# Four conditioned phases: Mamba, quantised feed-forward, attention, and normalised linear layer

A Trainium2 kernel in raw Bass, and a series of changes to it. Each change is traced through the code, then its result is given.

Each phase runs over four batches and begins with `Cond`, which handles a batch as four channel tiles of 512 columns. Sync loads a tile into `f`, vector clamps it into `ek` and `e`, scalar takes exponentials, gpsimd forms products, and vector runs two backward and two forward decay scans. gpsimd then adds `e` and `ve` to the backward sums, vector adds the two directions, scalar inverts the denominator by Ln and Exp, and vector multiplies the result into `cin`, which TensorE consumes. The nine regions of `work` have two slots each, or one in `attn_phase`, and tile j uses slot `j % self.slots`. Counting semaphores shared by all phases order these steps, with per-batch offsets such as `n * 12` for `products` and `order`.

## The inputs

The reference program's inputs, by name, type and shape:

~~~text
x: float32 [4, 512, 512]
fside_BxSxS_0: float32 [4, 512, 512]
cond_512: float32 [4, 128]
L0_cond_w: float32 [512]
L0_cond_u: float32 [512]
L0_attn_in_proj_w: float32 [2368, 512]
L0_attn_conv_w: float32 [1280, 4]
L0_attn_dt_bias: float32 [64]
L0_attn_A_log: float32 [64]
L0_attn_D: float32 [64]
L0_attn_norm_w: float32 [1024]
L0_attn_out_proj_w: float32 [512, 1024]
L0_cond2_w: float32 [512]
L0_cond2_u: float32 [512]
L0_ffn_w1: float32 [2048, 512]
L0_ffn_w2: float32 [512, 2048]
L1_cond_w: float32 [512]
L1_cond_u: float32 [512]
L1_attn_Wq: float32 [512, 2048]
L1_attn_Wk: float32 [512, 512]
L1_attn_Wv: float32 [512, 512]
L1_attn_Wo: float32 [2048, 512]
L1_cond2_w: float32 [512]
L1_cond2_u: float32 [512]
L1_ffn_W: float32 [512, 512]
L1_ffn_ln_w: float32 [512]
L1_ffn_ln_b: float32 [512]
~~~

## The kernel

This version passes the check below. Parts that the changes do not touch are left out, as marked.

~~~python
from contextlib import ExitStack
import numpy as np
import concourse.bass as bass
from concourse import mybir
F32 = mybir.dt.float32
BF16 = mybir.dt.bfloat16
ALU = mybir.AluOpType
ACT = mybir.ActivationFunctionType
AX = mybir.AxisListType
P = 128
B, S, C = 4, 512, 512
CT = C // P
TT = S // P
HID, STATE, HEADS, CONV, CHUNK = 1024, 128, 64, 4, 64
HP = HID // HEADS
HT = HID // P
HPT = P // HP
NCH = S // CHUNK
INNER = 4 * C
QH, KVH, HD = 32, 8, 64
QT = QH * HD // P
ROUND = 12582912.0
BIG = 1.0e30
EXP_LN = "natural_log_exp_and_others"
def apart(eng, k):
    eng.sem_inc(k.apart[eng.engine], 1)
class Link:
    def __init__(self, eng, sem, per, start):
        self.eng, self.sem, self.per, self.start, self.n = eng, sem, per, start, 0
    def __call__(self, ins):
        self.n += 1
        ins.then_inc(self.sem, 1)
        self.eng.wait_ge(self.sem, self.start + self.n)
    def close(self):
        assert self.n == self.per, (self.sem, self.n, self.per)
class Cond:
    def __init__(self, nc, work, cin, setup, which):
        self.nc, self.setup, self.which, self.cin = nc, setup, which, cin
        self.slots = r = work.shape[1] // 9
        self.f, self.ek, self.e, self.ekv, self.ve, self.nf, self.nb, self.df, self.db = (
            work[:, r * i:r * i + r, :] for i in range(9))
        self.past = B * (which - setup.first)
        (self.x_landed, self.clamped, self.exps, self.products, self.scanned, self.sums, self.den_ready, self.inverse,
         self.sigmoid, self.ready, self.order, self.ln_done, *self.f_landed) = setup.cond_sems
    def sync(self, sp, b, x_dram, f_dram):
        n = b + self.past
        sp.dma_start(self.cin[:, :, :], x_dram[b, :, :].rearrange("(j p) t -> p j t", p=P)).then_inc(self.x_landed, 16)
        for j in range(CT):
            if j >= self.slots:
                sp.wait_ge(self.products, n * 12 + 3 * (j - self.slots + 1))
                apart(sp, self.setup)
                sp.wait_ge(self.clamped, n * 8 + 2 * (j - self.slots + 1))
                apart(sp, self.setup)
            sp.dma_start(self.f[:, j % self.slots, :], f_dram[b, j * P:(j + 1) * P, :]).then_inc(self.f_landed[j % 2], 16)
    def scalar(self, act, b):
        nc, n = self.nc, b + self.past
        act.wait_ge(self.x_landed, n * 16 + 16)
        nc.scalar.activation(self.cin[:, :, :], self.cin[:, :, :], ACT.Sigmoid).then_inc(self.sigmoid, 1)
        nc.scalar.preload_act_table_set(EXP_LN)
        def exps(j):
            q = j % self.slots
            act.wait_ge(self.clamped, n * 8 + 2 * j + 2)
            nc.scalar.activation(self.ek[:, q, :], self.ek[:, q, :], ACT.Exp).then_inc(self.exps, 1)
            yield
            nc.scalar.activation(self.e[:, q, :], self.e[:, q, :], ACT.Exp).then_inc(self.exps, 1)
            yield
        def inverse(j):
            q = j % self.slots
            act.wait_ge(self.den_ready, n * 4 + j + 1)
            nc.scalar.activation(self.df[:, q, :], self.df[:, q, :], ACT.Ln).then_inc(self.ln_done, 1)
            yield
            act.wait_ge(self.ln_done, n * 4 + j + 1)
            nc.scalar.activation(self.df[:, q, :], self.df[:, q, :], ACT.Exp, scale=-1.0).then_inc(self.inverse, 1)
            yield
        lag = self.slots - 1
        for j in range(CT + lag):
            if j < CT:
                yield from exps(j)
            if j >= lag:
                yield from inverse(j - lag)
    def gpsimd(self, pool, b):
        nc, n = self.nc, b + self.past
        def products(j):
            q = j % self.slots
            pool.wait_ge(self.exps, n * 8 + 2 * j + 2)
            pool.wait_ge(self.f_landed[j % 2], n * 32 + 16 * (j // 2) + 16)
            nc.gpsimd.tensor_tensor(self.ekv[:, q, :], self.ek[:, q, :], self.f[:, q, :], ALU.mult).then_inc(self.products, 1)
            yield
            nc.gpsimd.tensor_tensor(self.e[:, q, :], self.e[:, q, :], self.ek[:, q, :], ALU.subtract).then_inc(self.products, 1)
            yield
            pool.wait_ge(self.products, n * 12 + 3 * j + 2)
            nc.gpsimd.tensor_tensor(self.ve[:, q, :], self.e[:, q, :], self.f[:, q, :], ALU.mult).then_inc(self.products, 1)
            yield
        def sums(j):
            q = j % self.slots
            pool.wait_ge(self.scanned, n * 16 + 4 * j + 4)
            nc.gpsimd.tensor_tensor(self.db[:, q, :], self.db[:, q, :], self.e[:, q, :], ALU.add).then_inc(self.sums, 1)
            yield
            nc.gpsimd.tensor_tensor(self.nb[:, q, :], self.nb[:, q, :], self.ve[:, q, :], ALU.add).then_inc(self.sums, 1)
            yield
        lag = self.slots - 1
        for j in range(CT + lag):
            if j < CT:
                yield from products(j)
            if j >= lag:
                yield from sums(j - lag)
    def vector(self, v, b):
        nc, setup, w, n = self.nc, self.setup, self.which, b + self.past
        one = bass.ds(b, 1) if not isinstance(b, int) else slice(b, b + 1)
        def clamp(j):
            q = j % self.slots
            v.wait_ge(self.f_landed[j % 2], n * 32 + 16 * (j // 2) + 16)
            if j >= self.slots:
                v.wait_ge(self.sums, n * 8 + 2 * (j - self.slots) + 2)
            nc.vector.tensor_scalar(self.ek[:, q, :], self.f[:, q, :], 30.0, None, ALU.min).then_inc(self.clamped, 1)
            nc.vector.tensor_scalar(self.e[:, q, :], self.f[:, q, :], setup.u[:, w, j:j + 1], 30.0, ALU.add, ALU.min).then_inc(self.clamped, 1)
        def finish(j):
            q = j % self.slots
            v.wait_ge(self.inverse, n * 4 + j + 1)
            nc.vector.scalar_tensor_tensor(out=self.nf[:, q, :], in0=self.nf[:, q, :], scalar=setup.gain[:, one],
                                           in1=self.df[:, q, :], op0=ALU.mult, op1=ALU.mult).then_inc(self.order, 1)
            yield
            v.wait_ge(self.order, n * 12 + 3 * j + 3)
            v.wait_ge(self.sigmoid, n + 1)
            nc.vector.tensor_tensor(self.cin[:, j, :], self.nf[:, q, :], self.cin[:, j, :], ALU.mult).then_inc(self.ready, 1)
            yield
        def scan(j, out, x, back):
            q = j % self.slots
            decay = setup.decay[:, w, j, one].broadcast_to([P, S])
            way = slice(None, None, -1) if back else slice(None)
            nc.vector.tensor_tensor_scan(out[:, q, way], decay, x[:, q, way], 0.0, ALU.mult, ALU.add).then_inc(self.scanned, 1)
        def sums(j):
            q = j % self.slots
            v.wait_ge(self.sums, n * 8 + 2 * j + 2)
            v.wait_ge(self.scanned, n * 16 + 4 * j + 4)
            nc.vector.tensor_tensor(self.df[:, q, :], self.df[:, q, :], self.db[:, q, :], ALU.add).then_inc(self.order, 1)
            yield
            nc.vector.tensor_tensor(self.nf[:, q, :], self.nf[:, q, :], self.nb[:, q, :], ALU.add).then_inc(self.order, 1)
            v.wait_ge(self.order, n * 12 + 3 * j + 2)
            nc.vector.tensor_scalar(self.df[:, q, :], self.df[:, q, :], 1e-8, None, ALU.max).then_inc(self.den_ready, 1)
            yield
        def middle(j):
            v.wait_ge(self.exps, n * 8 + 2 * j + 2)
            scan(j, self.db, self.ek, True)
            yield
            v.wait_ge(self.products, n * 12 + 3 * j + 3)
            scan(j, self.nb, self.ekv, True)
            yield
            scan(j, self.df, self.ek, False)
            yield
            scan(j, self.nf, self.ekv, False)
            yield
            yield from sums(j)
        if self.slots == 1:
            for j in range(CT):
                clamp(j)
                yield
                yield from middle(j)
                yield from finish(j)
        else:
            for j in range(CT + 2):
                if j < CT:
                    clamp(j)
                    yield
                if j >= 2:
                    yield from finish(j - 2)
                if 1 <= j <= CT:
                    yield from middle(j - 1)
def whole(part):
    for _ in part:
        pass
def passes(eng, body):
    with eng.Fori(0, B - 1) as b:
        body(b, True)
    body(B - 1, False)
class Consts:
    pass
def setup_phase(nc, ctx, a):
    k = Consts()
    k.apart = {e.engine: ctx.enter_context(nc.semaphore(f"apart_{n}"))
               for n, e in (("sync", nc.sync), ("tensor", nc.tensor), ("gpsimd", nc.gpsimd))}
    k.cond_sems = [ctx.enter_context(nc.semaphore(f"cond_{n}")) for n in (
        "x_landed clamped exps products scanned sums den_ready inverse sigmoid ready order ln_done f_landed0 f_landed1").split()]
    k.ident = ctx.enter_context(nc.sbuf_tensor("ident", [P, P], F32))
    k.identb = ctx.enter_context(nc.sbuf_tensor("identb", [P, P], BF16))
    k.ones = ctx.enter_context(nc.sbuf_tensor("ones", [P, P], F32))
    k.u = ctx.enter_context(nc.sbuf_tensor("u", [P, 4, CT], F32))
    k.decay = ctx.enter_context(nc.sbuf_tensor("decay", [P, 4, CT, B], F32))
    k.gain = ctx.enter_context(nc.sbuf_tensor("gain", [P, B], F32))
    with ExitStack() as c:
        w = c.enter_context(nc.sbuf_tensor("w", [P, 4 * CT], F32))
        cond = c.enter_context(nc.sbuf_tensor("condT", [P, B], F32))
        tf = c.enter_context(nc.sbuf_tensor("tf", [P, B], F32))
        half = c.enter_context(nc.sbuf_tensor("half", [P, B], F32))
        ps = c.enter_context(nc.psum_tensor("tf_ps", [P, B], F32))
        landed, ones, summed, sig, dec, done, first = (c.enter_context(nc.semaphore(f"setup_{n}"))
# ... lines 197 to 199 left out
            def _(sp):
                sp.dma_start(w[:, :], a["wT"]).then_inc(landed, 16)
                sp.dma_start(k.u[:, :, :], a["uT"]).then_inc(landed, 16)
                sp.dma_start(cond[:, :], a["condT"]).then_inc(landed, 16)
                sp.dma_start(k.ident[:, :], a["ident"]).then_inc(landed, 16)
                sp.dma_start(k.identb[:, :], a["identb"]).then_inc(landed, 16)
            @block.tensor
            def _(pe):
                pe.wait_ge(landed, 80)
                pe.wait_ge(ones, 1)
                nc.tensor.matmul(ps[:, :], k.ones[:, :], cond[:, :], start=True, stop=True).then_inc(summed, 1)
            @block.scalar
            def _(act):
                act.wait_ge(landed, 80)
                nc.scalar.activation(w[:, :], w[:, :], ACT.Exp).then_inc(dec, 1)
                act.wait_ge(dec, 1)
                nc.scalar.activation(w[:, :], w[:, :], ACT.Exp, scale=-1.0).then_inc(dec, 1)
                act.wait_ge(summed, 1)
                nc.scalar.activation(tf[:, :], ps[:, :], ACT.Sigmoid).then_inc(sig, 1)
            @block.vector
            def _(v):
                nc.vector.memset(k.ones[:, :], 1.0).then_inc(ones, 1)
                v.wait_ge(sig, 1)
                nc.vector.tensor_scalar(k.gain[:, :], tf[:, :], 0.2, 0.8, ALU.mult, ALU.add).then_inc(first, 1)
                nc.vector.tensor_scalar(half[:, :], tf[:, :], 0.5, 0.5, ALU.mult, ALU.add).then_inc(first, 1)
                v.wait_ge(first, 2)
                v.wait_ge(dec, 2)
                nc.vector.tensor_tensor(k.decay[:, :, :, :].rearrange("p w j b -> p (w j) b"),
                                        w[:, :].unsqueeze(2).broadcast_to([P, 4 * CT, B]),
                                        half[:, :].unsqueeze(1).broadcast_to([P, 4 * CT, B]), ALU.mult).then_inc(done, 1)
                v.wait_ge(done, 1)
    return k
def mamba_phase(nc, a, k, x_in, x_out):
    with ExitStack() as c:
        def sb(n, shape, dt=F32):
            return c.enter_context(nc.sbuf_tensor("m_" + n, shape, dt))
        def sem(n):
            return c.enter_context(nc.semaphore("m_" + n))
# ... lines 238 to 249 left out
        i64 = sb("i64", [HEADS, HEADS])
        cin = sb("cin", [P, CT, S])
        xc = sb("xc", [P, 10, S])
        xeo = sb("xeo", [P, 2, 2, TT, P])
        y = sb("y", [P, HT, S])
        xdec = y[:, :, :].rearrange("p m (t e) -> p (m t) e", t=TT)
        btok = sb("btok", [P, TT, 2, STATE])
        rows = sb("rows", [3 * NCH, HEADS * CHUNK], BF16)
        work = sb("work", [P, 18, S])
        prev = work[:, 0:14, :].rearrange("p (n h) e -> p n (h e)", h=2)
        dt_v, dt_e, dt_u, dt_l, dt_t, dA, dAc, dd = (work[0:HEADS, i, :] for i in range(8))
        r1, r2 = work[0:HEADS, 8, :], work[0:HEADS, 9, :]
        dtd = sb("dtd", [P, S])
        dtt = sb("dtt", [P, TT, P])
        eacc = sb("eacc", [P, S])
        parts = sb("parts", [HEADS, 3, S], BF16)
        neg12 = sb("neg12", [P, S], BF16)
        neg3i = sb("neg3i", [P, S], BF16)
        cdd = work[0:HEADS, 10, :].rearrange("p (n h) -> p n h", n=NCH)
        cd = sb("cd", [P, NCH, HEADS])
        cd8 = sb("cd8", [HEADS, NCH])
        cbs = sb("cbs", [P, TT, CHUNK])
        xpad = sb("xpad", [P, 2, CONV - 1 + S])
        acc = sb("acc", [P, 2, S])
        lmat = sb("lmat", [P, 3, HPT, CHUNK])
        ex = sb("ex", [P, 2, S])
        t1 = sb("t1", [P, S])
        yt = sb("yt", [P, S])
        rinv = ex[:, 0, :]
        eps = sb("eps", [P, 1])
        xres = xpad[:, :, CONV - 1:]
        bank = [c.enter_context(nc.psum_tensor(f"m_bank{i}", [P, 512], F32)) for i in range(8)]
        scratch = a["scratch"]
        cond = Cond(nc, work, cin, k, 0)
        weights = sem("weights")
        pe_in, pe_bt, pe_dt, pe_xt1, pe_cb, pe_cd, pe_st, pe_xt2, pe_yo, pe_ex, pe_seg, pe_yd, pe_ssq, pe_out = (
            sem("pe_" + n) for n in "in bt dt xt1 cb cd st xt2 yo ex seg yd ssq out".split())
        pe_z = sem("pe_z")
        act_evac, act_silu, act_dt, act_exp, act_ex, act_sq, act_rinv, act_zs, act_w, act_neg = (
            sem("act_" + n) for n in "evac silu dt exp ex sq rinv zs w neg".split())
        dv_conv, dv_taps, dv_bt, dv_dtt, dv_xdec, dv_cb, dv_cd, dv_st, dv_xeo, dv_m, dv_y, dv_res, dv_order, dv_init = (
            sem("dv_" + n) for n in "conv taps bt dtt xdec cb cd st xeo m y res order init".split())
        dv_yorder, dv_parts, dv_cdsb, dv_restmp = (sem("dv_" + n) for n in "yorder parts cdsb restmp".split())
        pool_st, pool_res = sem("pool_st"), sem("pool_res")
        pool_init = sem("pool_init")
        scr_out, scr_in = sem("scr_out"), sem("scr_in")
        res_in = [sem("res_in0"), sem("res_in1")]
        stored = sem("stored")
        NORDER = 9
        block = c.enter_context(nc.Block())
        @block.sync
        def _(sp):
            for dst, src in ((win[:, :, :], a["winT"]), (wout[:, :, :], a["woutT"]), (convw[:, :, :], a["convw"]),
                             (dvec[:, :], a["dvec"]), (normw[:, :], a["normw"]), (dtb[:, :], a["dtb"]),
                             (reset[:, :], a["reset"]), (expand[:, :, :], a["expand"]), (sel[:, :], a["sel"]),
                             (selmask[:, :, :], a["selmask"]), (ind[:, :, :], a["ind"]), (i64[:, :], a["ident"][0:64, 0:64]),
                             (neg3i[64:128, :], a["i64rep"])):
                sp.dma_start(dst, src).then_inc(weights, 16)
            with sp.Fori(0, B) as b:
                sp.wait_ge(pe_z, b * HT)
                apart(sp, k)
                sp.wait_ge(pe_yo, b * HT)
                apart(sp, k)
                cond.sync(sp, b, x_in, a["fT"])
                sp.wait_ge(dv_parts, b * 7 + 5)
                apart(sp, k)
                sp.dma_start(scratch.rearrange("k h t -> h k t"), parts[:, :, :]).then_inc(scr_out, 16)
                sp.wait_ge(scr_out, b * 16 + 16)
                apart(sp, k)
                sp.wait_ge(pe_seg, b * 32)
                apart(sp, k)
                for i in range(3):
                    sp.dma_start(rows[i * NCH:(i + 1) * NCH, :].rearrange("c (h l) -> c h l", h=HEADS),
                                 scratch[i, :, :].rearrange("h (c l) -> c h l", c=NCH)).then_inc(scr_in, 16)
                sp.wait_ge(dv_conv, b * 10 + 10)
                apart(sp, k)
                for o in range(CT):
                    if o >= 2:
# ... lines 328 to 342 left out
        def _(pe):
# ... lines 344 to 346 left out
            with pe.Fori(0, B) as b:
                def in_proj(n, first, width, out):
                    for i in range(CT):
                        if n < 11:
                            if n == 0:
                                pe.wait_ge(cond.ready, (b + cond.past) * CT + i + 1)
                        mm = nc.tensor.matmul(out[0:width, :], win[:, i, first:first + width], cin[:, i, :],
                                              start=(i == 0), stop=(i == CT - 1))
                    return mm
# ... lines 356 to 537 left out
        def _(pool):
            nc.gpsimd.memset(btok[:, :, :, :], 0.0).then_inc(pool_init, 1)
            nc.gpsimd.memset(xeo[:, :, :, :, :], 0.0).then_inc(pool_init, 1)
            nc.gpsimd.memset(eacc[:, :], 0.0).then_inc(pool_init, 1)
            with pool.Fori(0, B) as b:
                whole(cond.gpsimd(pool, b))
                pool.wait_ge(dv_cdsb, b + 1)
                for n in range(1, NCH - 1):
                    pool.wait_ge(dv_st, b * 14 + 2 * n)
                    nc.gpsimd.tensor_tensor(prev[:, n, :].rearrange("p (h e) -> p h e", h=HEADS),
                                            prev[:, n - 1, :].rearrange("p (h e) -> p h e", h=HEADS),
                                            cd[:, n, :].unsqueeze(2).broadcast_to([P, HEADS, HP]), ALU.mult).then_inc(pool_st, 1)
# ... lines 550 to 658 left out
                yl.close()
                rl = Link(v, dv_restmp, CT, b * CT)
                v.wait_ge(act_rinv, b * 2 + 2)
                for o in range(CT):
                    v.wait_ge(pe_out, b * CT + o + 1)
                    tmp = (yt[:, :], ex[:, 1, :])[o % 2]
                    rl(nc.vector.tensor_tensor(tmp, bank[o % 2][:, :], rinv, ALU.mult))
                    v.wait_ge(res_in[o % 2], b * 32 + 16 * (o // 2) + 16)
                    nc.vector.tensor_tensor(xres[:, o % 2, :], xres[:, o % 2, :], tmp, ALU.add).then_inc(dv_res, 1)
                rl.close()
def quantized_weight(nc, v, link, w, wq, scale, cols=2048):
    n = w.shape[1]
    for i in range(0, n, cols):
        part = w[:, i:i + cols]
        link(nc.vector.tensor_scalar(part, part, scale, ROUND, ALU.mult, ALU.add))
        link(nc.vector.tensor_scalar(part, part, ROUND + 1.0, ROUND - 1.0, ALU.min, ALU.max))
        link(nc.vector.tensor_scalar(wq[:, i:i + cols], part, ROUND, None, ALU.subtract))
def ffn0_phase(nc, a, k, x_in, x_out):
    with ExitStack() as c:
        def sb(n, shape, dt=F32):
            return c.enter_context(nc.sbuf_tensor("f_" + n, shape, dt))
        def sem(n):
            return c.enter_context(nc.semaphore("f_" + n))
        IT = INNER // P
        w = [sb("w1", [P, CT * INNER]), sb("w2", [P, IT * C])]
        w1q, w2q = sb("w1q", [P, CT, INNER], BF16), sb("w2q", [P, IT, C], BF16)
        wsc = sb("wsc", [P, 8])
        cin = sb("cin", [P, CT, S])
        work = sb("work", [P, 18, S])
        xr = sb("xr", [P, 2, C])
        xqt = sb("xqt", [P, 2, C], BF16)
        xq = sb("xq", [P, 2, CT, P], BF16)
        h = sb("h", [P, 2, INNER])
        hqt = sb("hqt", [P, 2, INNER], BF16)
        hq = sb("hq", [P, 2, IT, P], BF16)
        sc = sb("sc", [P, 2, 2, 10])
        halfpow = sb("halfpow", [P, 1])
        sqj = sb("sqj", [P, INNER], BF16)
        sqx = sb("sqx", [P, C], BF16)
        yo = sb("yo", [P, 2, C])
        xres = sb("xres", [P, CT, S])
        fb = [c.enter_context(nc.psum_tensor(f"f_bank{i}", [P, 512], F32)) for i in (0, 2, 3, 6, 7)]
        x_ps, m1_ps, m2_ps, o_ps = fb[0], fb[1:3], fb[3], fb[4]
        xq_ps = c.enter_context(nc.psum_tensor("f_xq_ps", [P, 1024], BF16))
        hq_ps = [c.enter_context(nc.psum_tensor(f"f_hq_ps{i}", [P, 1024], BF16)) for i in range(2)]
        cond = Cond(nc, work, cin, k, 1)
        w_landed, res_in, stored = sem("w_landed"), sem("res_in"), sem("stored")
        pe_sum, pe_x, pe_xq, pe_m1, pe_hq, pe_m2, pe_o = (sem("pe_" + n) for n in "sum x xq m1 hq m2 o".split())
        act_gelu, act_xq, act_y, act_first = (sem("act_" + n) for n in "gelu xq y first".split())
        pool_half = sem("pool_half")
        act_ss, pool_n, dv_ss, dv_scale = ([sem(n + "0"), sem(n + "1")] for n in ("act_ss", "pool_n", "dv_ss", "dv_scale"))
        dv_w, dv_wsum, dv_xq, dv_xt, dv_hq, dv_ht, dv_o, dv_order = (
            sem("dv_" + n) for n in "w wsum xq xt hq ht o order".split())
        block = c.enter_context(nc.Block())
        NW = 2 * (3 + 3 * 4)
        NQ = (1 + 5 + 2) * 2
        @block.sync
        def _(sp):
            sp.dma_start(w[0][:, :], a["w1T"].rearrange("p k n -> p (k n)")).then_inc(w_landed, 16)
            sp.dma_start(w[1][:, :], a["w2T"].rearrange("p k n -> p (k n)")).then_inc(w_landed, 16)
            with sp.Fori(0, B) as b:
                sp.wait_ge(pe_x, b * TT)
                apart(sp, k)
                cond.sync(sp, b, x_in, a["fT"])
                sp.dma_start(xres[:, :, :], x_in[b, :, :].rearrange("(j p) t -> p j t", p=P)).then_inc(res_in, 16)
                sp.wait_ge(dv_o, b * TT + TT)
                apart(sp, k)
                sp.dma_start(x_out[b, :, :].rearrange("(j p) t -> p j t", p=P), xres[:, :, :]).then_inc(stored, 16)
                sp.wait_ge(stored, b * 16 + 16)
                apart(sp, k)
        @block.tensor
        def _(pe):
# ... lines 731 to 733 left out
            with pe.Fori(0, B) as b:
                def tokens(t):
# ... lines 736 to 738 left out
                    for j in range(CT):
                        mm = nc.tensor.transpose(x_ps[:, j * P:(j + 1) * P], cin[:, j, t * P:(t + 1) * P], k.ident[:, :])
                    mm.then_inc(pe_x, 1)
                def up(t):
# ... lines 743 to 790 left out
        def _(act):
            with act.Fori(0, B) as b:
                whole(cond.scalar(act, b))
                def first(t):
                    q = t % 2
                    act.wait_ge(dv_xt, b * TT + t + 1)
                    nc.scalar.activation(sqx[:, :], xr[:, q, :], ACT.Square, accum_out=sc[:, q, 0, 0:1]).then_inc(act_ss[0], 1)
                    act.wait_ge(pe_xq, b * TT + t + 1)
                    nc.scalar.copy(xq[:, q, :, :].rearrange("p j e -> p (j e)"), xq_ps[:, 0:C]).then_inc(act_xq, 1)
                    act.wait_ge(dv_scale[0], b * TT + t + 1)
                    for o in range(4):
                        n = 4 * t + o
                        act.wait_ge(pe_m1, b * 16 + n + 1)
                        if o == 0 and t >= 2:
                            act.wait_ge(dv_hq, b * TT + t - 1)
                        nc.scalar.activation(h[:, q, o * 512:(o + 1) * 512], m1_ps[n % 2][:, :], ACT.Gelu, scale=sc[:, q, 0, 8:9]).then_inc(act_first, 1)
                    act.wait_ge(act_first, b * 16 + 4 * t + 4)
                    nc.scalar.activation(h[:, q, :], h[:, q, :], ACT.Gelu).then_inc(act_gelu, 1)
                    act.wait_ge(act_gelu, b * TT + t + 1)
                    nc.scalar.activation(sqj[:, :], h[:, q, :], ACT.Square, accum_out=sc[:, q, 1, 0:1]).then_inc(act_ss[1], 1)
                def last(t):
                    act.wait_ge(pe_m2, b * TT + t + 1)
                    act.wait_ge(dv_scale[1], b * TT + t + 1)
                    if t >= 2:
                        act.wait_ge(pe_o, b * TT + t - 1)
                    nc.scalar.activation(yo[:, t % 2, :], m2_ps[:, :], ACT.Copy, scale=sc[:, t % 2, 1, 8:9]).then_inc(act_y, 1)
                first(0)
                for t in range(TT):
                    if t + 1 < TT:
                        first(t + 1)
                    last(t)
        @block.gpsimd
        def _(pool):
            nc.gpsimd.memset(halfpow[:, :], 0.5).then_inc(pool_half, 1)
            pool.wait_ge(pool_half, 1)
            with pool.Fori(0, B) as b:
                whole(cond.gpsimd(pool, b))
                def norm(t, i):
                    pool.wait_ge(dv_ss[i], b * TT + t + 1)
                    nc.gpsimd.tensor_tensor(sc[:, t % 2, i, 2:3], sc[:, t % 2, i, 1:2], halfpow[:, :], ALU.pow).then_inc(pool_n[i], 1)
                norm(0, 0)
                for t in range(TT):
                    if t + 1 < TT:
                        norm(t + 1, 0)
                    norm(t, 1)
# ... lines 836 to 886 left out
                for t in range(TT):
                    if t + 1 < TT:
                        first(t + 1)
                    second(t)
                    if t:
                        last(t - 1)
                last(TT - 1)
                link.close()
def attn_phase(nc, a, k, x_in, x_out):
    with ExitStack() as c:
        def sb(n, shape, dt=F32):
            return c.enter_context(nc.sbuf_tensor("a_" + n, shape, dt))
        def sem(n):
            return c.enter_context(nc.semaphore("a_" + n))
        NP_ = 5
        LAG = 3
        NS = 2 * QT * TT
        wq, wk, wv, wo = sb("wq", [P, CT, QH * HD]), sb("wk", [P, CT, C]), sb("wv", [P, CT, C]), sb("wo", [P, QT, C])
        cos, sin = sb("cos", [P, S]), sb("sin", [P, S])
        causal = sb("causal", [P, P], BF16)
        cin = sb("cin", [P, CT, S])
        q = sb("q", [P, QT, S])
        keys = sb("keys", [P, KVH, S])
        values = sb("values", [P, TT, C])
        work = sb("work", [P, 8 + NP_, S])
        pt = [work[:, 0:4, :], work[:, 4:8, :]]
        probs = work[:, 8:8 + NP_, :]
        swapped = pt
        cwork = sb("cwork", [P, 9, S])
        kraw = cwork[:, 0:4, :]
        nmax = sb("nmax", [P, 8])
        total = sb("total", [P, 8])
        xres = sb("xres", [P, CT, S])
        bank = [c.enter_context(nc.psum_tensor(f"a_bank{i}", [P, 512], F32)) for i in range(8)]
        cond = Cond(nc, cwork, cin, k, 2)
        w_landed, res_in, stored = sem("w_landed"), sem("res_in"), sem("stored")
        big_landed = [sem(n + "_landed") for n in ("wk", "wv", "wq", "wo")]
        FIRST, TILE = 6, 29
        swap = [sem("swap0"), sem("swap1")]
        pe_qkv, pe_s, pe_t, pe_o, pe_out = (sem("pe_" + n) for n in "qkv s t o out".split())
        act_qkv, act_exp, act_o = (sem("act_" + n) for n in "qkv exp o".split())
        pool_rot, pool_p, pool_zero = (sem("pool_" + n) for n in "rot p zero".split())
        dv_cos, dv_rot, dv_k, dv_max, dv_inv, dv_pt, dv_res = (sem("dv_" + n) for n in "cos rot k max inv pt res".split())
        block = c.enter_context(nc.Block())
        @block.sync
        def _(sp):
            sp.dma_start(cos[:, :], a["cos"]).then_inc(w_landed, 16)
            sp.dma_start(sin[:, :], a["sin"]).then_inc(w_landed, 16)
            sp.dma_start(causal[:, :], a["causal"]).then_inc(w_landed, 16)
            cond.sync(sp, 0, x_in, a["fT"])
            def batch(b, ahead):
                for g in range(5):
                    sp.wait_ge(act_qkv, b * 24 + (4 if g == 0 else 8 + 4 * g))
                    apart(sp, k)
                    if g >= 2:
                        sp.wait_ge(dv_rot, b * QT + 4 * (g - 2))
                        apart(sp, k)
# ... lines 944 to 964 left out
        def _(pe):
            pe.wait_ge(w_landed, 3 * 16)
            pe.wait_ge(pool_zero, 1)
            def batch(b, ahead):
                for n in range(24):
# ... lines 970 to 977 left out
                    for i in range(CT):
                        if n < 4:
                            ops = wk[:, i, n * P:(n + 1) * P], cin[:, i, :]
                        elif n < 8:
                            ops = cin[:, i, (n - 4) * P:(n - 3) * P], wv[:, i, :]
                        else:
                            ops = wq[:, i, (n - 8) * P:(n - 7) * P], cin[:, i, :]
                        mm = nc.tensor.matmul(out, *ops, start=(i == 0), stop=(i == CT - 1))
                    mm.then_inc(pe_qkv, 1)
# ... lines 987 to 1076 left out
        def _(pool):
            nc.gpsimd.memset(keys[:, :, :], 0.0).then_inc(pool_zero, 1)
            whole(cond.gpsimd(pool, 0))
            pool.wait_ge(w_landed, 3 * 16)
            def batch(b, ahead):
                later = cond.gpsimd(pool, b + 1) if ahead else iter(())
                for g in range(5):
                    for i in range(4):
                        pool.wait_ge(swap[g % 2], b * (192, 128)[g % 2] + 64 * (g // 2) + 64)
                        nc.gpsimd.tensor_tensor(swapped[g % 2][:, i, :], swapped[g % 2][:, i, :], sin[:, :], ALU.mult).then_inc(pool_rot, 1)
                for n in range(NS):
                    w = (n % TT + 1) * P
                    pool.wait_ge(dv_inv, b * NS + n + 1)
                    apart(pool, k)
                    nc.gpsimd.tensor_scalar(probs[:, n % NP_, 0:w], probs[:, n % NP_, 0:w], total[:, n % 8:n % 8 + 1], 1.0,
                                            ALU.mult, ALU.mult).then_inc(pool_p, 1)
                    if n >= FIRST and (n - FIRST) % TILE in (6, 8, 10, 17, 19):
                        next(later, None)
                whole(later)
            passes(pool, batch)
# ... lines 1097 to 1131 left out
                for n in range(NS + LAG):
                    if n < NS:
                        largest(n)
                    if 0 <= n - 1 < NS:
                        inverse(n - 1)
                    if n >= LAG:
                        place(n - LAG)
                    if n >= FIRST and (n - FIRST) % TILE in (0, 9, 12, 13, 14, 21, 22, 27, 28):
                        next(later, None)
                whole(later)
                for o in range(CT):
                    v.wait_ge(pe_out, b * CT + o + 1)
                    if o == 0:
                        v.wait_ge(res_in, b * 16 + 16)
                    nc.vector.tensor_tensor(xres[:, o, :], xres[:, o, :], bank[o % 2][:, :], ALU.add).then_inc(dv_res, 1)
            passes(v, batch)
def ffn1_phase(nc, a, k, x_in, x_out):
    with ExitStack() as c:
        def sb(n, shape, dt=F32):
            return c.enter_context(nc.sbuf_tensor("l_" + n, shape, dt))
        def sem(n):
            return c.enter_context(nc.semaphore("l_" + n))
        w = sb("w", [P, CT, C])
        ln = sb("ln", [P, 2, CT])
        wsc = sb("wsc", [P, 4])
        mean_of = sb("mean_of", [P, P])
        eps = sb("eps", [P, 1])
        cin = sb("cin", [P, CT, S])
        work = sb("work", [P, 18, S])
        sq = sb("sq", [P, CT, S])
        rstd = sb("rstd", [P, S])
        xres = sb("xres", [P, CT, S])
        bank = [c.enter_context(nc.psum_tensor(f"l_bank{i}", [P, 512], F32)) for i in range(6)]
        cond = Cond(nc, work, cin, k, 3)
        w_landed, res_in, stored = sem("w_landed"), sem("res_in"), sem("stored")
        pe_sum, pe_mean, pe_var, pe_out = (sem("pe_" + n) for n in "sum mean var out".split())
        act_sq, act_rstd, act_xn = (sem("act_" + n) for n in "sq rstd xn".split())
        dv_w, dv_wsum, dv_xc, dv_xn, dv_res, dv_const = (sem("dv_" + n) for n in "w wsum xc xn res const".split())
        block = c.enter_context(nc.Block())
        NW = 2 + 3
        @block.sync
        def _(sp):
            sp.dma_start(w[:, :, :], a["wf"]).then_inc(w_landed, 16)
            sp.dma_start(ln[:, 0, :], a["lnw"]).then_inc(w_landed, 16)
            sp.dma_start(ln[:, 1, :], a["lnb"]).then_inc(w_landed, 16)
            with sp.Fori(0, B) as b:
                sp.wait_ge(pe_out, b * CT)
                apart(sp, k)
                cond.sync(sp, b, x_in, a["fT"])
                sp.dma_start(xres[:, :, :], x_in[b, :, :].rearrange("(j p) t -> p j t", p=P)).then_inc(res_in, 16)
                sp.wait_ge(dv_res, b * CT + CT)
                apart(sp, k)
                sp.dma_start(x_out[b, :, :].rearrange("(j p) t -> p j t", p=P), xres[:, :, :]).then_inc(stored, 16)
                sp.wait_ge(stored, b * 16 + 16)
                apart(sp, k)
        @block.tensor
        def _(pe):
            pe.wait_ge(dv_wsum, 1)
            nc.tensor.matmul(bank[0][:, 0:1], k.ones[:, :], wsc[:, 0:1], start=True, stop=True).then_inc(pe_sum, 1)
            pe.wait_ge(dv_w, NW)
            pe.wait_ge(dv_const, 2)
            with pe.Fori(0, B) as b:
                pe.wait_ge(dv_xc, b * CT)
                for j in range(CT):
                    pe.wait_ge(cond.ready, (b + cond.past) * CT + j + 1)
                    mm = nc.tensor.matmul(bank[0][:, :], mean_of[:, :], cin[:, j, :], start=(j == 0), stop=(j == CT - 1))
                mm.then_inc(pe_mean, 1)
                for j in range(CT):
                    pe.wait_ge(act_sq, b * CT + j + 1)
                    mm = nc.tensor.matmul(bank[1][:, :], mean_of[:, :], sq[:, j, :], start=(j == 0), stop=(j == CT - 1))
                mm.then_inc(pe_var, 1)
                pe.wait_ge(act_xn, b * CT + CT)
                pe.wait_ge(dv_res, b * CT)
                for o in range(CT):
                    for j in range(CT):
                        mm = nc.tensor.matmul(bank[2 + o][:, :], w[:, j, o * P:(o + 1) * P], cin[:, j, :], start=(j == 0), stop=(j == CT - 1))
                    mm.then_inc(pe_out, 1)
        @block.scalar
        def _(act):
            act.wait_ge(w_landed, 48)
            act.wait_ge(dv_const, 2)
            with act.Fori(0, B) as b:
                whole(cond.scalar(act, b))
                for j in range(CT):
                    act.wait_ge(dv_xc, b * CT + j + 1)
                    nc.scalar.activation(sq[:, j, :], cin[:, j, :], ACT.Square).then_inc(act_sq, 1)
                act.wait_ge(pe_var, b + 1)
                nc.scalar.activation(rstd[:, :], bank[1][:, :], ACT.Ln, bias=eps[:, 0:1]).then_inc(act_rstd, 1)
                act.wait_ge(act_rstd, b * 2 + 1)
                nc.scalar.activation(rstd[:, :], rstd[:, :], ACT.Exp, scale=-0.5).then_inc(act_rstd, 1)
                for j in range(CT):
                    act.wait_ge(dv_xn, b * CT + j + 1)
                    nc.scalar.activation(cin[:, j, :], cin[:, j, :], ACT.Identity, scale=ln[:, 0, j:j + 1], bias=ln[:, 1, j:j + 1]).then_inc(act_xn, 1)
        @block.gpsimd
        def _(pool):
            with pool.Fori(0, B) as b:
                whole(cond.gpsimd(pool, b))
        @block.vector
        def _(v):
            nc.vector.memset(mean_of[:, :], 1.0 / C).then_inc(dv_const, 1)
            nc.vector.memset(eps[:, :], 1e-5).then_inc(dv_const, 1)
            v.wait_ge(w_landed, 48)
            flat = w[:, :, :].rearrange("p k n -> p (k n)")
            nc.vector.tensor_reduce(wsc[:, 0:1], flat, AX.X, ALU.add, apply_absolute_value=True).then_inc(dv_wsum, 1)
            wl = Link(v, dv_w, NW, 0)
            v.wait_ge(pe_sum, 1)
            wl(nc.vector.tensor_scalar(wsc[:, 1:2], bank[0][:, 0:1], 1.0 / (C * C), None, ALU.mult))
            wl(nc.vector.reciprocal(wsc[:, 2:3], wsc[:, 1:2]))
            quantized_weight(nc, v, wl, flat, flat, wsc[:, 2:3])
            wl.close()
            with v.Fori(0, B) as b:
                whole(cond.vector(v, b))
                v.wait_ge(pe_mean, b + 1)
                for j in range(CT):
                    v.wait_ge(cond.ready, (b + cond.past) * CT + j + 1)
                    nc.vector.tensor_tensor(cin[:, j, :], cin[:, j, :], bank[0][:, :], ALU.subtract).then_inc(dv_xc, 1)
                v.wait_ge(act_rstd, b * 2 + 2)
                for j in range(CT):
                    nc.vector.tensor_tensor(cin[:, j, :], cin[:, j, :], rstd[:, :], ALU.mult).then_inc(dv_xn, 1)
                v.wait_ge(res_in, b * 16 + 16)
                for o in range(CT):
                    v.wait_ge(pe_out, b * CT + o + 1)
                    nc.vector.tensor_tensor(xres[:, o, :], xres[:, o, :], bank[2 + o][:, :], ALU.add).then_inc(dv_res, 1)
def build(nc, a, out, last=4, first=0):
    with ExitStack() as ctx:
# ... lines 1257 to 1259 left out
        for n in range(first, last):
            nxt = out if n == last - 1 else nc.dram_tensor(f"resid{n}", (B, C, S), F32, kind="Internal").ap()
            (mamba_phase, ffn0_phase, attn_phase, ffn1_phase)[n](nc, a, k, x, nxt)
            x = nxt
def tiles(w):
    return np.ascontiguousarray(w.reshape(-1, P, w.shape[1]).transpose(1, 0, 2))
def columns(v):
    return np.ascontiguousarray(v.reshape(-1, P).T)
def constants():
# ... lines 1269 to 1289 left out
    return {
        "ident": i128, "identb": i128.astype(bf), "reset": reset, "expand": expand,
        "sel": np.concatenate([i64, i64]).astype(bf), "selmask": selmask.astype(bf),
        "ind": ind.reshape(3 * NCH, TT, P).astype(bf), "i64rep": np.tile(i64, (1, S // 64)).astype(bf),
        "cos": np.tile(cos, (4, 1)), "sin": np.concatenate([-sin, sin, -sin, sin]), "causal": causal.astype(bf),
# ... lines 1295 to 1313 left out
def kernel(**inputs):
    import concourse.bacc as bacc
    from concourse.bass_utils import run_bass_kernel_spmd as run
    nc = bacc.Bacc("TRN2", target_bir_lowering=False, num_devices=1)
    arrays = laid_out(inputs)
    a = {n: nc.dram_tensor("in_" + n, v.shape, mybir.dt.from_np(v.dtype), kind="ExternalInput").ap() for n, v in arrays.items()}
    a["scratch"] = nc.dram_tensor("dA_parts", (3, HEADS, S), BF16, kind="Internal").ap()
    out = nc.dram_tensor("out_xT", (B, C, S), F32, kind="ExternalOutput").ap()
# ... lines 1322 to 1325 left out
~~~

## The check

Each version is built for the chip and then run in the instruction-level simulator with its race detector on. The run must end, and the outputs must be finite and agree with the reference within bounds. A version can fail by a data race (a PSUM bank conflict among them), a semaphore race, a deadlock, NaN or inf, wrong values, a read of memory that it has not written, or a refusal by the build. The simulator fills memory that was never written with NaN and refuses most reads of bytes that still belong to an earlier tile.

## Change 1, to the kernel above

~~~diff
--- before.py
+++ after.py
@@ -36,9 +36,9 @@
 class Cond:
     def __init__(self, nc, work, cin, setup, which):
         self.nc, self.setup, self.which, self.cin = nc, setup, which, cin
-        self.slots = r = work.shape[1] // 9
-        self.f, self.ek, self.e, self.ekv, self.ve, self.nf, self.nb, self.df, self.db = (
-            work[:, r * i:r * i + r, :] for i in range(9))
+        self.slots = r = work.shape[1] // 6
+        self.f, self.ek, self.e, self.ekv, self.nb, self.db = (work[:, r * i:r * i + r, :] for i in range(6))
+        self.ve, self.df, self.nf = self.f, self.ek, self.ekv
         self.past = B * (which - setup.first)
         (self.x_landed, self.clamped, self.exps, self.products, self.scanned, self.sums, self.den_ready, self.inverse,
          self.sigmoid, self.ready, self.order, self.ln_done, *self.f_landed) = setup.cond_sems
~~~

The change packs `Cond` into six regions of `work` instead of nine, so that `ve`, `df` and `nf` share storage with `f`, `ek` and `ekv`, and `slots` is computed with a divisor of 6. Two things are to be checked: whether gpsimd can reach `sums(j)` without needing a `clamp` that vector issues only after `middle(j)`, and whether every reload of `f` follows the gpsimd read of `ve`.

With 18 rows in `work`, `self.slots` becomes 18 // 6 = 3, so gpsimd's `lag` is 2 and its order is products(0), products(1), products(2), sums(0). products(2) waits for `exps` 6, which needs `clamped` 6 from clamp(2). Vector issues clamp(0), clamp(1), middle(0), and middle(0) waits for `sums` 2 before clamp(2) is issued, which closes a circle.

The reload of tile 3 into slot 0 waits for `products` 3 and `clamped` 2. The second add of sums(0) reads `ve`, now the same bytes, and neither count covers it.

Both lie behind a third fault, in clamp(0), which precedes middle(0). `if j >= self.slots:` skips the waits for tile 2, so the loads of tiles 0 and 2 are issued with no wait between them, both on `self.f_landed[0]`. clamp(0) waits for 16 there, and increments of either load can fill that count. The DMA page of the Trainium skill states that such a wait can pass before the first load has landed.

Verdict: it fails with a semaphore race.

Result: the version failed with a semaphore race.

~~~text
SemaphoreRace: DVE (I-2103) waits for semaphore $115 cond_f_landed0 >= 16, which can be met by SP (I-127) (incremented it to 16) and also by SP (I-137) (incremented it to 32): on hardware the wait may pass after either.
~~~

## Change 2, to the kernel above

~~~diff
--- before.py
+++ after.py
@@ -36,9 +36,9 @@
 class Cond:
     def __init__(self, nc, work, cin, setup, which):
         self.nc, self.setup, self.which, self.cin = nc, setup, which, cin
-        self.slots = r = work.shape[1] // 9
-        self.f, self.ek, self.e, self.ekv, self.ve, self.nf, self.nb, self.df, self.db = (
-            work[:, r * i:r * i + r, :] for i in range(9))
+        self.slots = r = work.shape[1] // 6
+        self.f, self.ek, self.e, self.ekv, self.nb, self.db = (work[:, r * i:r * i + r, :] for i in range(6))
+        self.ve, self.df, self.nf = self.f, self.ek, self.ekv
         self.past = B * (which - setup.first)
         (self.x_landed, self.clamped, self.exps, self.products, self.scanned, self.sums, self.den_ready, self.inverse,
          self.sigmoid, self.ready, self.order, self.ln_done, *self.f_landed) = setup.cond_sems
@@ -47,9 +47,7 @@
         sp.dma_start(self.cin[:, :, :], x_dram[b, :, :].rearrange("(j p) t -> p j t", p=P)).then_inc(self.x_landed, 16)
         for j in range(CT):
             if j >= self.slots:
-                sp.wait_ge(self.products, n * 12 + 3 * (j - self.slots + 1))
-                apart(sp, self.setup)
-                sp.wait_ge(self.clamped, n * 8 + 2 * (j - self.slots + 1))
+                sp.wait_ge(self.sums, n * 8 + 2 * (j - self.slots + 1))
                 apart(sp, self.setup)
             sp.dma_start(self.f[:, j % self.slots, :], f_dram[b, j * P:(j + 1) * P, :]).then_inc(self.f_landed[j % 2], 16)
     def scalar(self, act, b):
@@ -146,8 +144,10 @@
             v.wait_ge(self.products, n * 12 + 3 * j + 3)
             scan(j, self.nb, self.ekv, True)
             yield
+            v.wait_ge(self.scanned, n * 16 + 4 * j + 1)
             scan(j, self.df, self.ek, False)
             yield
+            v.wait_ge(self.scanned, n * 16 + 4 * j + 2)
             scan(j, self.nf, self.ekv, False)
             yield
             yield from sums(j)
@@ -159,11 +159,11 @@
                 yield from finish(j)
         else:
             for j in range(CT + 2):
+                if j >= 2:
+                    yield from finish(j - 2)
                 if j < CT:
                     clamp(j)
                     yield
-                if j >= 2:
-                    yield from finish(j - 2)
                 if 1 <= j <= CT:
                     yield from middle(j - 1)
 def whole(part):
@@ -280,7 +280,7 @@
         xres = xpad[:, :, CONV - 1:]
         bank = [c.enter_context(nc.psum_tensor(f"m_bank{i}", [P, 512], F32)) for i in range(8)]
         scratch = a["scratch"]
-        cond = Cond(nc, work, cin, k, 0)
+        cond = Cond(nc, work[:, 0:12, :], cin, k, 0)
         weights = sem("weights")
         pe_in, pe_bt, pe_dt, pe_xt1, pe_cb, pe_cd, pe_st, pe_xt2, pe_yo, pe_ex, pe_seg, pe_yd, pe_ssq, pe_out = (
             sem("pe_" + n) for n in "in bt dt xt1 cb cd st xt2 yo ex seg yd ssq out".split())
@@ -296,6 +296,7 @@
         res_in = [sem("res_in0"), sem("res_in1")]
         stored = sem("stored")
         NORDER = 9
+        print("left", nc.sbuf_bytes_remaining)
         block = c.enter_context(nc.Block())
         @block.sync
         def _(sp):
@@ -684,7 +685,7 @@
         w1q, w2q = sb("w1q", [P, CT, INNER], BF16), sb("w2q", [P, IT, C], BF16)
         wsc = sb("wsc", [P, 8])
         cin = sb("cin", [P, CT, S])
-        work = sb("work", [P, 18, S])
+        work = sb("work", [P, 12, S])
         xr = sb("xr", [P, 2, C])
         xqt = sb("xqt", [P, 2, C], BF16)
         xq = sb("xq", [P, 2, CT, P], BF16)
@@ -912,7 +913,7 @@
         pt = [work[:, 0:4, :], work[:, 4:8, :]]
         probs = work[:, 8:8 + NP_, :]
         swapped = pt
-        cwork = sb("cwork", [P, 9, S])
+        cwork = sb("cwork", [P, 6, S])
         kraw = cwork[:, 0:4, :]
         nmax = sb("nmax", [P, 8])
         total = sb("total", [P, 8])
@@ -1157,7 +1158,7 @@
         mean_of = sb("mean_of", [P, P])
         eps = sb("eps", [P, 1])
         cin = sb("cin", [P, CT, S])
-        work = sb("work", [P, 18, S])
+        work = sb("work", [P, 12, S])
         sq = sb("sq", [P, CT, S])
         rstd = sb("rstd", [P, S])
         xres = sb("xres", [P, CT, S])
~~~

The change packs `Cond` into six regions by sharing storage, shrinks the work buffers to match (in `mamba_phase` only the slice given to `Cond`), gates `f` reloads on `sums`, adds two `scanned` waits, and moves `finish` ahead of `clamp`. Two things are to be checked: whether every reader of `ek` and `ekv` is done before the scans overwrite them as `df` and `nf`, and whether the `sums` wait in `sync` is always reachable.

`ek` is read by gpsimd's first two products and by the backward scan into `db`. Before the forward scan writes `df` over it, vector waits for `products` 3j + 3, all three products of tile j, and for `scanned` 4j + 1, the increment of the `db` scan itself. `ekv` is read by the backward scan into `nb`, and `scanned` 4j + 2 covers that before the `nf` scan. When clamp(j) reuses the slot, finish(j - 2), or finish(j - 1) with one slot, stands in front, and its wait on `order` follows the last read of `df`. products(j) writes `ekv` over `nf` after `exps` 2j + 2, behind clamp(j), which vector's in-order queue runs after that finish has read `nf`. Each overwrite comes after its readers.

With two slots, load 2 waits for `sums` 2. gpsimd runs products(0), products(1), sums(0), which need loads 0 and 1 only, and vector issues middle(0) after clamp(1). finish(0) needs inverse(0), which scalar issues ahead of exps(2). Load 3 needs sums(1), behind products(2), hence load 2. With one slot, load j waits for `sums` 2j, which tile j - 1 supplies alone. No load waits for itself.

Verdict: it passes the check.

Result: the version passed the check.

## Change 3, on top of change 2

~~~diff
--- before.py
+++ after.py
@@ -144,10 +144,8 @@
             v.wait_ge(self.products, n * 12 + 3 * j + 3)
             scan(j, self.nb, self.ekv, True)
             yield
-            v.wait_ge(self.scanned, n * 16 + 4 * j + 1)
             scan(j, self.df, self.ek, False)
             yield
-            v.wait_ge(self.scanned, n * 16 + 4 * j + 2)
             scan(j, self.nf, self.ekv, False)
             yield
             yield from sums(j)
@@ -159,11 +157,11 @@
                 yield from finish(j)
         else:
             for j in range(CT + 2):
-                if j >= 2:
-                    yield from finish(j - 2)
                 if j < CT:
                     clamp(j)
                     yield
+                if j >= 2:
+                    yield from finish(j - 2)
                 if 1 <= j <= CT:
                     yield from middle(j - 1)
 def whole(part):
~~~

The change removes the two `scanned` waits before the forward scans in `middle` and puts `clamp(j)` back ahead of `finish(j - 2)`. Two things are to be checked: whether `df` of tile `j - 2` is no longer needed when `clamp(j)` writes `ek` in the same slot, and whether the backward scans have finished reading `ek` and `ekv` when the forward scans write there.

`df` shares its bytes with `ek`. At loop step 2 vector issues clamp(2), which waits for `f_landed[0]` 32 and `sums` 2, and only then finish(0), which reads `df` of slot 0 after `inverse` 1. Neither of clamp(2)'s waits covers scalar's Ln and Exp on `df` or the read in finish(0), so live data can be overwritten. This fault sits in step 2; middle(0) is issued in step 1 and is met first.

In middle(0) the backward scan into `db` reads `ek` and increments `scanned` to 1. The next wait, `products` 3, rises from gpsimd after exps and clamps and says nothing about that scan. The `nb` scan follows, then the forward scan that writes `df` onto `ek`, with no wait on `scanned`. The backward scan reads element 0 last; the forward scan writes it first. The VectorE page of the Trainium skill states that an instruction that is not held can start before the previous one has drained, so queue order does not complete the read. The write to `ek` races with it.

Verdict: it fails with a data race.

Result: the version failed with a data race.

~~~text
RaceCondition: Single-core race (core 0)
WRITE(m_work) without proper synchronization with prior op READ(m_work) which is DVE instruction #21, but this WRITE is only synchronized with DVE instructions through #18.
Prior Instruction I-2111 : DVE TensorScalarPtr out=[dt.float32@m_work_set+5631:[[9216, 128], [-1, 512]]] in=[dt.float32@decay_set:R[DVE_tmp_2114][[64, 128], [0, 512]], 0, dt.float32@m_work_set+1535:[[9216, 128], [-1, 512]]] op0=AluOpType.mult reverse0=False op1=AluOpType.add reverse1=False apply_transpose=False is_tensor_scalar_addr=False is_scalar_tensor_tensor=True is_tensor_tensor_scan=True negate_second_output=False  update:S[cond_scanned]++1
[cut]
~~~

## Change 4, on top of change 2

~~~diff
--- before.py
+++ after.py
@@ -47,7 +47,9 @@
         sp.dma_start(self.cin[:, :, :], x_dram[b, :, :].rearrange("(j p) t -> p j t", p=P)).then_inc(self.x_landed, 16)
         for j in range(CT):
             if j >= self.slots:
-                sp.wait_ge(self.sums, n * 8 + 2 * (j - self.slots + 1))
+                sp.wait_ge(self.products, n * 12 + 3 * (j - self.slots + 1))
+                apart(sp, self.setup)
+                sp.wait_ge(self.clamped, n * 8 + 2 * (j - self.slots + 1))
                 apart(sp, self.setup)
             sp.dma_start(self.f[:, j % self.slots, :], f_dram[b, j * P:(j + 1) * P, :]).then_inc(self.f_landed[j % 2], 16)
     def scalar(self, act, b):
~~~

The change makes `sync` wait on `products` and `clamped`, instead of `sums`, before it reloads a slot of `f`. Two things are to be checked: whether the gpsimd add that reads `ve` has finished before the DMA writes the same slot of `f`, and whether the two counts cover every `clamp` and `products` access to that slot, in `attn_phase` with its single slot too.

In slot 0, `ve` is `f`, the bytes that the load of tile 2 writes. That load waits for `products` 3 and `clamped` 2. `products` reaches 3 when gpsimd has written `ve` of tile 0. gpsimd then runs products(1), and the adds of sums(0) only after `scanned` 4, the fourth scan of middle(0). The second add reads `ve`. Neither of these two waits depends on `scanned` or `sums`, so the DMA may start at `products` 3 and take `f_landed[0]` to 32 before that add is issued. gpsimd's only wait on `f_landed[0]` so far was for 16, in products(0), so nothing orders the add against the second load.

The two counts do cover what they name: `clamped` 2(j - slots + 1) is both clamps of the displaced tile, and `products` 3(j - slots + 1) is all three products. With one slot, load j waits for 3j and 2j, again without sums(j - 1). The read of `ve` stays outside both, and `nb` can take raw values of tile 2: a data race.

Verdict: it fails with a data race.

Result: the version failed with a data race.

~~~text
RaceCondition: Single-core race (core 0)
READ(m_work) without proper synchronization with prior op WRITE(m_work) that updates cond_f_landed0 to 32, but this READ only waited on cond_f_landed0 >= 16. The prior op is SDMA packets on HWDGE queue of SP (qSPDynamicHW) engines 0,1,2,3,4,5,6,7,8,9,10,11,12,13,14,15 (#21 on engine 0).
Prior Instruction I-147 :  SP DMACopy out=[dt.float32@m_work_set:[[9216, 128], [1, 512]], R64[SP_bcreg0_lo:SP_bcreg0_hi]] in=[dt.float32@in_fT_set:R[SP_tmp_145][[512, 128], [1, 512]], R64[SP_bcreg0_lo:SP_bcreg0_hi]] queue=qSPDynamicHW mode=Copy oob_is_err=True cce_op=AluOpType.bypass single_packet=False ant_dge_precooked=True  update:S[cond_f_landed0]+=16
[cut]
~~~
